# A change to a kernel

A Trainium2 kernel in raw Bass for eight cores. Each change is traced through the code before it is run; then its result is given, and at the end why.

## The inputs

From the reference program:

~~~python
kernel_name = 'mk_decoder_preln_d1_seqx_r2_50cb2d'
~~~

The reference program's inputs, by name, type and shape, before any split over the cores:

~~~text
x: float32 [2, 2048, 512]
ctx_768: float32 [2, 128, 384]
L0_attn_ln1_w: float32 [512]
L0_attn_ln2_w: float32 [512]
L0_attn_time_decay: float32 [512]
L0_attn_time_first: float32 [512]
L0_attn_time_mix_k: float32 [512]
L0_attn_time_mix_v: float32 [512]
L0_attn_time_mix_r: float32 [512]
L0_attn_W_key: float32 [512, 512]
L0_attn_W_value: float32 [512, 512]
L0_attn_W_recept: float32 [512, 512]
L0_attn_W_out: float32 [512, 512]
L0_attn_time_mix_k2: float32 [512]
L0_attn_time_mix_r2: float32 [512]
L0_attn_W_key2: float32 [512, 2048]
L0_attn_W_value2: float32 [2048, 512]
L0_attn_W_recept2: float32 [512, 512]
L0_xattn_Wq: float32 [512, 1024]
L0_xattn_Wk: float32 [384, 1024]
L0_xattn_Wv: float32 [384, 1024]
L0_xattn_Wo: float32 [1024, 512]
L0_xattn_bo: float32 [512]
L0_ffn_w_gate: float32 [2048, 512]
L0_ffn_w_up: float32 [2048, 512]
L0_ffn_w_down: float32 [512, 2048]
~~~

## The kernel

This version passes the check below. Parts that the changes do not touch are left out, as marked.

~~~python
import numpy as np
import concourse.bass as bass
from concourse import mybir
ALU = mybir.AluOpType
ACT = mybir.ActivationFunctionType
F32 = mybir.dt.float32
F32R = mybir.dt.float32r
BF16 = mybir.dt.bfloat16
AX_X = mybir.AxisListType.X
CORES = 8
P = 128
D = 512
KT = D // P
SEQS = 2
SEQ = 2048
PER_SEQ = CORES // SEQS
OWN = SEQ // PER_SEQ
TT = OWN // P
HALO = 2
CH = 512
PRE = (SEQ - OWN) // CH
ROWS = PRE * CH + HALO + OWN
HEADS = 16
# ... lines 24 to 28 left out
PAIRS = HEADS // 2
# ... lines 30 to 33 left out
IT = INNER // P
NI = INNER // D
EPS_LN = 1e-5
EPS_RMS = 1e-6
CLIP = 20.0
E_CLIP = 485165195.40979
E_UNCLIP = 2.061153622438558e-09
MAGIC = 1.5 * 2.0 ** 23
FLOOR = 1e-5
SCALE = DH ** -0.5
N = [CH] * PRE + [HALO + OWN // 2, OWN // 2]
CHUNKS = len(N)
START = [sum(N[:c]) for c in range(CHUNKS)]
TILES = [list(range(KT * c, KT * c + KT)) for c in range(PRE)] + [[12, 13, 14], [15, 16]]
NTILES = 17
FIRST_OWN_TILE = 12
COLUMN = [[P * i for i in range(KT)]] * PRE + [[0, HALO, HALO + P], [0, P]]
OUT_COLUMN = {0: (PRE, 0), 1: (PRE, HALO), 2: (PRE, HALO + P), 3: (PRE + 1, 0), 4: (PRE + 1, P)}
SHARES = [2, 2, 2, 3, 3]
SPLITS = [KT * s for s in SHARES]
# ... lines 54 to 71 left out
def wait(eng, sem, value):
    if value > 0:
        eng.wait_ge(sem, value)
def build_program(nc, t):
# ... lines 76 to 88 left out
    ident = small("ident", [P, P])
# ... lines 90 to 96 left out
    nothing = small("nothing", [P, 1])
# ... lines 98 to 161 left out
    cmx_hi, at = fixed("cm_x_hi", [P, KT, OWN], F32R, at)
    cmx_lo, at = fixed("cm_x_lo", [P, KT, OWN], F32R, at)
    k0 = at
    k_hi, k_lo = [None, None], [None, None]
    for i in range(2):
        k_hi[i], at = fixed(f"cm_k_hi{i}", [P, KT, OWN], F32R, at)
        k_lo[i], at = fixed(f"cm_k_lo{i}", [P, KT, OWN], F32R, at)
    rl, at = fixed("cm_rl", [P, 2, OWN], F32, at)
    cm_hT, mx_at = fixed("cm_hT", [P, KT, OWN + 1], F32, k0)
    cm_mx = [fixed(f"cm_mx{i}", [P, OWN], F32, mx_at + i * OWN * 4)[0] for i in range(3)]
    cm_mx += [fixed(f"cm_mx{i + 3}", [P, OWN], F32, at - 2 * OWN * 4 + i * OWN * 4)[0] for i in range(2)]
    assert mx_at + 3 * OWN * 4 <= k0 + 2 * KT * OWN * 4
    CMX = len(cm_mx)
    kv0 = at
    kb_hi, at = fixed("xa_kb_hi", [P, PAIRS, 2, KEYS], F32R, kv0)
    kb_lo, at = fixed("xa_kb_lo", [P, PAIRS, 2, KEYS], F32R, at)
    vb_hi, at = fixed("xa_vb_hi", [P, PAIRS, 2, P], F32R, at)
    vb_lo, kv_end = fixed("xa_vb_lo", [P, PAIRS, 2, P], F32R, at)
    at = work
    xa_xl, _ = fixed("xa_xl", [P, TT, D], F32, at)
    E, at = fixed("xa_E", [P, SLOTS, GH, KEYS], F32, at)
    xx0 = at
    xa_hi, at = fixed("xa_x_hi", [P, KT, OWN], F32R, xx0)
    xa_lo, at = fixed("xa_x_lo", [P, KT, OWN], F32R, at)
    q_hi, at = fixed("xa_q_hi", [P, PAIRS, OWN], F32R, at)
    q_lo, at = fixed("xa_q_lo", [P, PAIRS, OWN], F32R, at)
# ... lines 188 to 191 left out
    xqT, at = fixed("ff_xqT", [P, KT, OWN], BF16, at)
    S, at = fixed("ff_S", [P, 2, D], F32, at)
# ... lines 194 to 197 left out
    ps = nc.alloc_psum_tensor("ps", [P, 8, D], F32).ap()
# ... lines 199 to 202 left out
    K, V, R, O, KEY0, CK, REC, KEY1, VAL0, KEY2, VAL1, KEY3, VAL2, VAL3, CV, Q0, Q1, O0, O1 = range(19)
    KEY = [KEY0, KEY1, KEY2, KEY3]
    VAL = [VAL0, VAL1, VAL2, VAL3]
    source = {K: cols_panel(t["w_key"], 0), V: cols_panel(t["w_value"], 0), R: cols_panel(t["w_recept"], 0),
              O: cols_panel(t["w_out"], 0), REC: cols_panel(t["w_recept2"], 0),
              Q0: cols_panel(t["w_q"], 0), Q1: cols_panel(t["w_q"], 1),
              O0: rows_panel(t["w_o"], 0), O1: rows_panel(t["w_o"], 1)}
# ... lines 210 to 212 left out
    split_order = [K, V, R, O, KEY0, REC, KEY1, VAL0, KEY2, VAL1, KEY3, VAL2, VAL3, Q0, Q1, O0, O1]
    place_in_order = {n: i for i, n in enumerate(split_order)}
# ... lines 215 to 220 left out
    for i, n in enumerate(split_order[2:5]):
        stream += [("w", n), ("m", i)]
    stream += [("m", i) for i in range(3, MAGS_TM)] + [("w", n) for n in (REC, KEY1, VAL0, KEY2)]
    AFTER_KEY = [[("m", 6)], [("w", VAL1)], [("w", KEY3)], [("w", VAL2)], [("m", 7)], [("w", VAL3)], [("m", 8)],
                 [("m", 9)], [("m", 10)], [("m", 11)], [("w", Q0)], [("w", Q1), ("w", O0)]]
    stream += [e for es in AFTER_KEY for e in es] + [("w", O1)]
    assert len(stream) == len(split_order) + 3 * NI and len(AFTER_KEY) == IT - KT
    stream += [("f", i) for i in range(3 * NI)]
    raw_at = {e: i for i, e in enumerate(stream)}
    FF_AFTER = [CV, Q0, Q1]
# ... lines 231 to 235 left out
    for i, p_at in enumerate((ring0 + ff_slot[2] * SLOT, xx0)):
        p_hi[i], p_at = fixed(f"xa_p_hi{i}", [P, GH, OWN], F32R, p_at)
        p_lo[i], _ = fixed(f"xa_p_lo{i}", [P, GH, OWN], F32R, p_at)
    ctx_k, _ = fixed("xa_ctx_k", [P, CT, HEADS * DH], F32, ring0 + (CK % RING) * SLOT)
    ctx_v, _ = fixed("xa_ctx_v", [P, CT, HEADS * DH], F32, ring0 + (CV % RING) * SLOT)
# ... lines 241 to 255 left out
    mag_done, total_done, mean_done = sem("mag_done"), sem("total_done"), sem("mean_done")
# ... lines 257 to 279 left out
    rec_done, gate_done = sem("rec_done"), sem("gate_done")
    val_done, gv_done, x1_done = sem("val_done"), sem("gv_done"), sem("x1_done")
    kv_zeroed, ctx_done, kv_hi_done, kv_done = sem("kv_zeroed"), sem("ctx_done"), sem("kv_hi_done"), sem("kv_done")
    xa_stats, xa_scales, xa_norm_done = sem("xa_stats"), sem("xa_scales"), sem("xa_norm_done")
    xa_T_done, xa_hi_done, xa_lo_done = sem("xa_T_done"), sem("xa_hi_done"), sem("xa_lo_done")
    q_done, qhi_done, qlo_done = sem("q_done"), sem("qhi_done"), sem("qlo_done")
# ... lines 286 to 289 left out
    ff_stats, ff_scales, ff_norm_done = sem("ff_stats"), sem("ff_scales"), sem("ff_norm_done")
    xscale, xround, xq_done = sem("xscale"), sem("xround"), sem("xq_done")
    xqT_ready, xqT_done = sem("xqT_ready"), sem("xqT_done")
    g_done, u_done, silu_done, prod_done = sem("g_done"), sem("u_done"), sem("silu_done"), sem("prod_done")
    hmag, hfloor, hscale, hround = sem("hmag"), sem("hfloor"), sem("hscale"), sem("hround")
    hq_done, hT_ready, hT2_done = sem("hq_done"), sem("hT_ready"), sem("hT2_done")
# ... lines 296 to 302 stand in the diff
    LNW, DECAY, FIRST, MIXES = 0, 1, 2, 3
    LNW2, MIXES2 = 6, 7
    def bank(i):
        return ps[:, i, :]
    def tm_pT(c, k):
        if c == CHUNKS - 1:
            return ps[:, k // 2, k % 2 * N[c]:(k % 2 + 1) * N[c]]
        return ps[:, (0, 1, 6, 7)[k], 0:N[c]]
    pK = [bank(2), bank(3)]
    pV = ps[:, 4:6, :]
    pR = bank(6)
    pOut = [bank(i) for i in (7, 0, 1, 2, 3)]
    cm_halo = bank(4)
    cm_pT = [bank(i) for i in (5, 0, 1, 7)]
    cm_pK = [bank(4), bank(3)]
    cm_pR = [bank(5), bank(7)]
# ... lines 319 to 325 stand in the diff
    pW = [bank(0), bank(1)]
    xa_out = [bank(i) for i in (4, 3, 2, 7)]
    pG = [bank(0), bank(1)]
    pU = [bank(4), bank(3)]
    ff_pT = [bank(i).bitcast(BF16).rearrange("p (a n) -> p a n", n=P) for i in (5, 6)]
# ... lines 331 to 337 stand in the diff
        return x[:, o:o + n]
    def mx_part(c, n):
        return mx[:, n * N[c]:(n + 1) * N[c]]
    def ek_pair(c, h):
        n, o = N[c], 2 * h * N[c] if c >= PRE else 0
        return ek[:, o:o + 2 * n].rearrange("p (m n) -> p m n", m=2)
# ... lines 344 to 348 left out
    with nc.Block() as block:
        @block.sync
        def _(sp):
            x = t["x"]
            def load_x(c):
                s = c % 2
                wait(sp, T_done, KT * (c - 1))
# ... lines 356 to 398 left out
            sp.wait_ge(*panel_used[CK - RING])
# ... lines 400 to 402 left out
            sp.dma_start(x_own[:, :, :], x[r0:r0 + OWN, :].rearrange("(t p) f -> p t f", p=P)).then_inc(own_in, 16)
# ... lines 404 to 407 left out
            sp.wait_ge(*panel_used[CV - RING])
# ... lines 409 to 416 left out
        def _(pool):
# ... lines 418 to 424 left out
            g.memset(ident[:, :], 0.0).then_inc(ident_done, 1)
            pool.wait_ge(ident_done, 1)
            g.affine_select(out=ident[:, :], in_=ident[:, :], compare_op=ALU.not_equal, fill=1.0,
# ... lines 428 to 430 left out
            g.tensor_copy(identb[:, :], ident[:, :]).then_inc(ident_done, 1)
# ... lines 432 to 434 left out
            def tm_scales(c):
                tl = slice(TILES[c][0], TILES[c][-1] + 1)
# ... lines 437 to 440 left out
                link.mark(g.tensor_scalar(s[4], var, 1.0 + EPS_RMS, EPS_RMS * EPS_LN, ALU.mult, ALU.add))
                link.mark(g.tensor_tensor(s[5], zero[:, 0:n], m, ALU.subtract))
# ... lines 443 to 445 left out
                g.tensor_tensor(s[3], s[2], s[5], ALU.mult).then_inc(scale_done, 1)
                if c >= PRE:
# ... lines 448 to 451 left out
                    link.mark(g.tensor_tensor(s[1], s[5], s[0], ALU.mult))
            def tm_layernorm(c):
                link.settle()
                for i, tile in enumerate(TILES[c]):
                    g.tensor_scalar(xt[:, tile - FIRST_OWN_TILE, :], xi[:, c % 2, i, :], sc[:, 0, tile:tile + 1],
                                    sc[:, 1, tile:tile + 1], ALU.mult, ALU.add).then_inc(xn_done, 1)
# ... lines 458 to 461 left out
            def tm_gated(c, h):
                pair = 2 * (c - PRE) + h
                pool.wait_ge(num_done, pair + 1)
                for m in range(2):
                    pool.wait_ge(recip_y, 2 * pair + m + 1)
                    y = num[c - PRE][:, 2 * h + m, 0:N[c]]
                    g.tensor_tensor(y, y, den[h][:, m, 0:N[c]], ALU.mult).then_inc(y_done, 1)
            def tm_y_low(c, h):
                for m in range(2):
                    k = 2 * h + m
                    pool.wait_ge(yhi_done, KT * (c - PRE) + k + 1)
                    g.tensor_tensor(y_lo[c - PRE][:, k, 0:N[c]], num[c - PRE][:, k, 0:N[c]],
                                    y_hi[c - PRE][:, k, 0:N[c]].bitcast(F32), ALU.subtract).then_inc(ylo_done, 1)
# ... lines 475 to 526 left out
            def quantised(i):
# ... lines 528 to 530 left out
                else:
                    pool.wait_ge(pv_done, PAIRS - 2)
# ... lines 533 to 543 left out
            for u in range(UNITS):
                pool.wait_ge(recip_done, u + 1)
                e = E[:, u % SLOTS, :, :]
                g.tensor_tensor(e, e, sm[:, u % SLOTS, :].unsqueeze(2).broadcast_to([P, GH, KEYS]),
                                ALU.mult).then_inc(prob_done, 1)
# ... lines 549 to 553 left out
            def round_x(tt):
                pool.wait_ge(xround, tt + 1)
                g.tensor_scalar(xq[:, tt, :], ff_xl[:, tt, :], 1.0, -MAGIC, ALU.mult, ALU.add).then_inc(xq_done, 1)
# ... lines 557 to 561 left out
            for tt in range(TT):
# ... lines 563 to 565 left out
                for n in range(2 if tt < TT - 1 else 1):
                    pool.wait_ge(hround, 2 * tt + n + 1)
                    wait(pool, hT_ready, 2 * (tt - 2) + n + 1)
# ... lines 569 to 572 left out
        def _(act):
# ... lines 574 to 577 left out
            s.activation(ew[:, :], ew[:, :], ACT.Exp, scale=-1.0).then_inc(ew_done, 1)
            def weight_high(n):
                i = raw_at[("w", n)]
                act.wait_ge(raw_in[i % RAW], 16 * (i // RAW + 1))
                if n >= RING:
                    act.wait_ge(*panel_used[n - RING])
                s.activation(w_hi[n % RING][:, :, :], raw[i % RAW][:, :, :], ACT.Copy).then_inc(hi_done, 1)
            def tm_normalise(c):
                act.wait_ge(scale_done, c + 1)
                for i, tile in enumerate(TILES[c]):
# ... lines 588 to 591 left out
                    s.activation(xi[:, c % 2, i, :], xi[:, c % 2, i, :], ACT.Identity, bias=sc[:, 3, tile:tile + 1],
                                 scale=sc[:, 2, tile:tile + 1]).then_inc(hp_done, 1)
            def tm_transposed(c):
                n = N[c]
                if c:
                    act.wait_ge(mx_done, SPLIT0[c])
                    s.activation(hT[:, :, 0], hT[:, :, N[c - 1]], ACT.Copy).then_inc(shift_done, 1)
# ... lines 599 to 604 left out
                for k in range(KT):
                    act.wait_ge(T_done, KT * c + k + 1)
                    s.activation(hT[:, k, 1:n + 1], tm_pT(c, k), ACT.Copy,
                                 scale=vec[:, LNW, k:k + 1]).then_inc(hT_done, 1)
                    tm_part(c, k)
            def tm_part(c, n):
                i, k = n // KT, n % KT
                s.activation(mx_part(c, n), tm_pT(c, k), ACT.Copy,
                             scale=gain[:, i, k:k + 1]).then_inc(part_done, 1)
# ... lines 614 to 616 left out
            def tm_highs(c, i):
                done = [k_done, v_done, r_done][i]
                for k in range(KT):
                    n = i * KT + k
                    act.wait_ge(mx_done, SPLIT0[c] + n + 1)
                    if k == 0:
                        if i < 2:
                            wait(act, done, KT * c)
# ... lines 625 to 628 left out
                    s.activation(x_part(x_hi, c, i, k), mx_part(c, n), ACT.Copy).then_inc(xhi_done, 1)
# ... lines 630 to 639 left out
            def tm_receptance(c, m):
                if c >= PRE:
                    act.wait_ge(r_done, KT * (c - PRE) + m + 1)
                    s.activation(er[m // 2][:, m % 2, 0:N[c]], pR[:, 0:N[c]], ACT.Exp,
                                 scale=-1.0).then_inc(er_done, 1)
# ... lines 645 to 649 left out
            def tm_y_high(c, h):
                for m in range(2):
                    k = 2 * h + m
                    act.wait_ge(y_done, KT * (c - PRE) + k + 1)
                    s.activation(y_hi[c - PRE][:, k, 0:N[c]], num[c - PRE][:, k, 0:N[c]], ACT.Copy).then_inc(yhi_done, 1)
            tm_normalise(0)
            weight_high(K)
            tm_transposed(0)
            tm_highs(0, 0)
            weight_high(V)
# ... lines 660 to 664 left out
            for c in range(CHUNKS - 1):
# ... lines 666 to 677 left out
                if not own:
                    weight_high(next(weights))
# ... lines 680 to 710 left out
            weight_high(REC)
            for gi, (a, b) in enumerate(CM_GROUPS):
                act.wait_ge(cm_scales, 4 * (gi + 1))
                for j in range(a, b):
                    s.activation(cm_hp[:, j, :], xt[:, j, :], ACT.Copy,
                                 scale=cm_sc[:, 0, j:j + 1]).then_inc(cm_hp_done, 1)
            def cm_part(n):
                wait(act, cm_xlo_done, n - CMX + 1)
                s.activation(cm_mx[n % CMX][:, :], cm_pT[n % KT], ACT.Copy,
                             scale=gain[:, 3 + n // KT, n % KT:n % KT + 1]).then_inc(cm_part_done, 1)
            def cm_high(n):
                act.wait_ge(cm_mx_done, n + 1)
                dest = cmx_hi if n < KT else k_hi[1]
                s.activation(dest[:, n % KT, :], cm_mx[n % CMX][:, :], ACT.Copy).then_inc(cm_xhi_done, 1)
            for n in range(KT + 2):
                if n < KT:
                    act.wait_ge(cm_T_done, n + 1)
                    s.activation(cm_hT[:, n, 1:OWN + 1], cm_pT[n], ACT.Copy,
                                 scale=vec[:, LNW2, n:n + 1]).then_inc(cm_hT_done, 1)
# ... lines 730 to 734 left out
            def kv_high(part):
                act.wait_ge(kv_zeroed, 2 * part + 2)
                for b in range(2):
                    act.wait_ge(ctx_done, 2 * part + b + 1)
                    for hi, _, src in context_blocks(part, b, ctx_banks[part][b], kb_hi, kb_lo, vb_hi, vb_lo):
                        s.activation(hi, src, ACT.Copy).then_inc(kv_hi_done, 1)
            def cm_k_high(m):
                act.wait_ge(sq_done, m + 1)
                if m == KT:
                    act.wait_ge(rec_done, TT)
                if m >= 2 * KT and m % KT == 0:
                    act.wait_ge(*panel_used[VAL[m // KT - 2]])
                s.activation(k_hi[m // KT % 2][:, m % KT, :], rl[:, m % 2, :], ACT.Copy).then_inc(khi_done, 1)
            for n in range(KT, 2 * KT):
                cm_high(n)
            weight_high(KEY1)
            weight_high(VAL0)
            for m in range(IT):
                cm_k_high(m)
                for kind, n in AFTER_KEY[m - KT] if m >= KT else ():
                    weight_high(n) if kind == "w" else magnitudes(n)
                if m == KT - 1:
                    act.wait_ge(base_done, TT)
                    for tt in range(TT):
                        act.wait_ge(rec_done, tt + 1)
                        s.activation(gate[:, tt, :], cm_pR[tt % 2], ACT.Sigmoid).then_inc(gate_done, 1)
                        if tt == 1:
# ... lines 762 to 780 stand in the diff
                    act.wait_ge(pT_done, u - SLOTS + 1)
                for h in range(GH):
                    ins = s.activation(E[:, u % SLOTS, h, :], pS[u % 4][:, h, :], ACT.Exp,
                                       bias=nm[:, u % SLOTS, h:h + 1], accum_out=sm[:, u % SLOTS, h:h + 1])
                ins.then_inc(exp_done, 1)
            def p_high(u):
                gq, tt = u // TT, u % TT
                act.wait_ge(pT_done, u + 1)
                if u == 0:
                    act.wait_ge(*panel_used[Q1])
                if tt == 0:
                    wait(act, pv_done, 2 * (gq - 1))
                s.activation(p_hi[gq % 2][:, :, tt * P:(tt + 1) * P], pP[u % 2], ACT.Copy).then_inc(phi_done, 1)
            def o_high(i):
                act.wait_ge(pv_done, i + 1)
                s.activation(q_hi[:, i, :], pW[i % 2], ACT.Copy).then_inc(ohi_done, 1)
            def raise_late(i):
                j = raw_at[("f", i)]
                w = raw[j % RAW][:, :, :]
                act.wait_ge(raw_in[j % RAW], 16 * (j // RAW + 1))
# ... lines 801 to 808 stand in the diff
                if u < UNITS:
                    exponentials(u)
                elif u == UNITS:
                    s.activation(nothing[:, :], zero[:, 0:1], ACT.Silu)
                if 0 <= u - LAG < UNITS:
                    p_high(u - LAG)
# ... lines 815 to 818 left out
            def ff_normalise(tt):
                act.wait_ge(ff_scales, 4 * (tt + 1))
                s.activation(ff_xl[:, tt, :], xt[:, 1 + tt, :], ACT.Identity, bias=ln_sc[:, 1, 1, tt:tt + 1],
                             scale=ln_sc[:, 1, 0, tt:tt + 1]).then_inc(ff_norm_done, 1)
            def ff_scale_x(tt):
                act.wait_ge(xscale, XSC * (tt + 1))
                s.activation(ff_xl[:, tt, :], ff_xl[:, tt, :], ACT.Identity, bias=magic[:, :],
                             scale=xs[:, 2, tt:tt + 1]).then_inc(xround, 1)
# ... lines 827 to 833 left out
            def silu(tt, n):
                i = NI * tt + n
                act.wait_ge(g_done, i + 1)
                wait(act, prod_done, i - 1)
                s.activation(S[:, n % 2, :], pG[n % 2], ACT.Silu, scale=xs[:, 3, tt:tt + 1]).then_inc(silu_done, 1)
            def scale_h(tt):
                act.wait_ge(hscale, 4 * (tt + 1))
                for n in range(2 if tt < TT - 1 else 1):
                    hs_ = slice(n * INNER // 2, (n + 1) * INNER // 2)
                    s.activation(G[:, tt % 2, hs_], G[:, tt % 2, hs_], ACT.Identity, bias=magic[:, :],
                                 scale=hs[:, tt % 2, 2:3]).then_inc(hround, 1)
            def take_h(tt):
                for n in range(2 if tt < TT - 1 else 1):
                    act.wait_ge(hT_ready, 2 * tt + n + 1)
                    if n == 0:
                        wait(act, down_done, tt)
                    s.activation(hT2[:, n * IT // 2:(n + 1) * IT // 2, :], pH[n], ACT.Copy).then_inc(hT2_done, 1)
# ... lines 851 to 862 left out
        def _(dve):
# ... lines 864 to 867 left out
            v.tensor_tensor(gain[:, 0:3, :], vec[:, MIXES:MIXES + 3, :],
                            vec[:, LNW:LNW + 1, :].broadcast_to([P, 3, KT]), ALU.mult).then_inc(tables_done, 1)
            v.tensor_tensor(gain[:, 3:5, :], vec[:, MIXES2:MIXES2 + 2, :],
                            vec[:, LNW2:LNW2 + 1, :].broadcast_to([P, 2, KT]), ALU.mult).then_inc(tables_done, 1)
            v.tensor_scalar(rest[:, 0:3, :], vec[:, MIXES:MIXES + 3, :], -1.0, 1.0, ALU.mult,
                            ALU.add).then_inc(tables_done, 1)
            v.tensor_scalar(rest[:, 3:5, :], vec[:, MIXES2:MIXES2 + 2, :], -1.0, 1.0, ALU.mult,
                            ALU.add).then_inc(tables_done, 1)
            stat = Chain(dve, stats)
            def tm_statistics(c):
# ... lines 878 to 885 left out
                for i, tile in enumerate(TILES[c]):
                    stat.mark(v.bn_aggr(mv[:, tile, :], st[:, i, :]))
                assert stat.k == stats_after(c)
            def weight_low(n):
                i = raw_at[("w", n)]
                dve.wait_ge(hi_done, place_in_order[n] + 1)
                v.tensor_tensor(w_lo[n % RING][:, :, :], raw[i % RAW][:, :, :],
                                w_hi[n % RING][:, :, :].bitcast(F32), ALU.subtract).then_inc(lo_done, 1)
            def tm_mix(c, parts):
                wait(dve, shift_done, c)
                for n in parts:
# ... lines 897 to 899 left out
                    v.scalar_tensor_tensor(out=a, in0=hT[:, k, 0:N[c]], scalar=rest[:, i, k:k + 1], in1=a,
                                           op0=ALU.mult, op1=ALU.add).then_inc(mx_done, 1)
            def tm_lows(c, i):
                for n in range(i * KT, i * KT + KT):
                    dve.wait_ge(xhi_done, SPLIT0[c] + n + 1)
                    xh, xl = (x_part(b, c, i, n % KT) for b in (x_hi, x_lo))
                    v.tensor_tensor(xl, mx_part(c, n), xh.bitcast(F32), ALU.subtract).then_inc(xlo_done, 1)
            steps = Chain(dve, wkv)
            def tm_recurrence(c, h):
                n, own = N[c], c >= PRE
                g = KT * c + 2 * h + 2
                ms = slice(2 * h, 2 * h + 2)
# ... lines 912 to 915 left out
                if own:
                    wait(dve, num_done, pairs)
# ... lines 918 to 926 left out
                steps.mark(v.tensor_scalar(e[:, :, 0:HALO], e[:, :, 0:HALO], real[:, c:c + 1], None, ALU.mult))
                dve.wait_ge(v_done, g)
                if own:
                    nu, dn = num[c - PRE][:, ms, 0:n], den[h][:, :, 0:n]
                    steps.settle(1)
                    steps.mark(v.tensor_tensor(nu, et, pV[:, :, 0:n], ALU.mult))
# ... lines 933 to 944 left out
                if own:
                    steps.settle(2)
                    wait(dve, y_done, 2 * (pairs - 1))
# ... lines 948 to 982 left out
            for c in range(CHUNKS):
# ... lines 984 to 999 left out
                if c < PRE:
                    weight_low(next(weights))
# ... lines 1002 to 1015 left out
            weight_low(REC)
            dve.wait_ge(cm_halo_T_done, 1)
            v.tensor_tensor(cm_hT[:, :, 0], cm_halo.rearrange("p (k n) -> p k n", k=KT)[:, :, HALO - 1],
                            vec[:, LNW2, :], ALU.mult).then_inc(cm_shift_done, 1)
            dve.wait_ge(cm_shift_done, 1)
            def cm_low(n):
                dve.wait_ge(cm_xhi_done, n + 1)
                hi, lo = (cmx_hi, cmx_lo) if n < KT else (k_hi[1], k_lo[1])
                v.tensor_tensor(lo[:, n % KT, :], cm_mx[n % CMX][:, :], hi[:, n % KT, :].bitcast(F32),
                                ALU.subtract).then_inc(cm_xlo_done, 1)
            def cm_mix(n):
# ... lines 1027 to 1030 left out
                v.scalar_tensor_tensor(out=a, in0=cm_hT[:, k, 0:OWN], scalar=rest[:, 3 + n // KT, k:k + 1], in1=a,
                                       op0=ALU.mult, op1=ALU.add).then_inc(cm_mx_done, 1)
# ... lines 1033 to 1041 left out
            def kv_low(part):
                for b in range(2):
                    dve.wait_ge(kv_hi_done, 4 * part + 2 * b + 2)
                    for hi, lo, src in context_blocks(part, b, ctx_banks[part][b], kb_hi, kb_lo, vb_hi, vb_lo):
                        v.tensor_tensor(lo, src, hi.bitcast(F32), ALU.subtract).then_inc(kv_done, 1)
            def cm_relu(m):
# ... lines 1048 to 1055 left out
                v.tensor_tensor(r, r, r, ALU.mult).then_inc(sq_done, 1)
            def cm_k_low(m):
                dve.wait_ge(khi_done, m + 1)
                i = m // KT % 2
                v.tensor_tensor(k_lo[i][:, m % KT, :], rl[:, m % 2, :], k_hi[i][:, m % KT, :].bitcast(F32),
                                ALU.subtract).then_inc(klo_done, 1)
            for m in range(IT):
# ... lines 1063 to 1068 left out
                if m == 1:
                    weight_low(KEY1)
                if m == 2:
                    weight_low(VAL0)
                if m == KT:
                    weight_low(KEY2)
                for kind, n in AFTER_KEY[m - 1 - KT] if m > KT else ():
                    if kind == "w":
                        weight_low(n)
# ... lines 1078 to 1081 left out
                if m == KT - 1:
                    kv_low(0)
# ... lines 1084 to 1087 left out
            weight_low(Q1)
            dve.wait_ge(total_done, 3)
            mlink.mark(v.tensor_scalar(mean[:, :, 0], pMean[:, 0:3], 1.0 / (D * INNER), FLOOR, ALU.mult, ALU.max))
            mlink.settle()
            mlink.mark(v.tensor_scalar(mean[:, :, 2], mean[:, :, 0], 1.0 / 127.0, None, ALU.mult))
            v.reciprocal(mean[:, :, 1], mean[:, :, 0]).then_inc(mean_done, 1)
            weight_low(O0)
# ... lines 1095 to 1103 left out
            for tt in range(TT):
                dve.wait_ge(val_done, tt + 1)
                dve.wait_ge(gate_done, tt + 1)
                v.tensor_tensor(cm_acc[tt], gate[:, tt, :], cm_acc[tt], ALU.mult).then_inc(gv_done, 1)
                dve.wait_ge(base_done, tt + 1)
                dve.wait_ge(gv_done, tt + 1)
                v.tensor_tensor(xt[:, 1 + tt, :], xt[:, 1 + tt, :], cm_acc[tt], ALU.add).then_inc(x1_done, 1)
                for a, b in LN_GROUPS:
                    if b == tt + 1:
                        dve.wait_ge(x1_done, b)
                        ln_statistics(0, range(a, b), xa_stat)
            def quantise_up(i):
                j = raw_at[("f", i)]
                w = raw[j % RAW][:, :, :]
                dve.wait_ge(raw_in[j % RAW], 16 * (j // RAW + 1))
                dve.wait_ge(mean_done, 1)
                v.tensor_scalar(w, w, mean[:, i // NI, 1:2], MAGIC, ALU.mult, ALU.add).then_inc(up_done, 1)
            def quantise_clamp(i):
                w = raw[raw_at[("f", i)] % RAW][:, :, :]
                if i < 2 * NI:
                    dve.wait_ge(up_done, i + 1)
# ... lines 1125 to 1141 stand in the diff
                v.reciprocal(sm[:, u % SLOTS, :], sm[:, u % SLOTS, :]).then_inc(recip_done, 1)
            def p_low(u):
                cols = slice(u % TT * P, (u % TT + 1) * P)
                b = u // TT % 2
                dve.wait_ge(phi_done, u + 1)
                v.tensor_tensor(p_lo[b][:, :, cols], pP[u % 2], p_hi[b][:, :, cols].bitcast(F32),
                                ALU.subtract).then_inc(plo_done, 1)
            def o_low(i):
                dve.wait_ge(ohi_done, i + 1)
                v.tensor_tensor(q_lo[:, i, :], pW[i % 2], q_hi[:, i, :].bitcast(F32),
                                ALU.subtract).then_inc(olo_done, 1)
            def maxima(u):
                dve.wait_ge(s_done, u + 1)
                if u >= SLOTS:
# ... lines 1156 to 1165 stand in the diff
            maxima(0)
            for u in range(STEPS + 1):
                if u + 1 < UNITS:
                    maxima(u + 1)
                if 1 <= u <= UNITS:
                    reciprocals(u - 1)
                if 0 <= u - LAG - 1 < UNITS:
                    p_low(u - LAG - 1)
                if u in FFQ_STEPS:
                    quantise_up(FFQ_EARLY + FFQ_STEPS.index(u))
                if u - 1 in FFQ_STEPS:
                    quantise_clamp(FFQ_EARLY + FFQ_STEPS.index(u - 1))
                if u in SPLIT:
                    o_low(SPLIT[u])
                if u - 1 in LATE_STEPS:
                    quantise_clamp(2 * NI + LATE_STEPS.index(u - 1))
# ... lines 1182 to 1189 left out
            def x_scales(tt):
# ... lines 1191 to 1197 left out
                xchain.mark(v.tensor_scalar(a[3], a[0], mean[:, 0, 2:3], None, ALU.mult))
                xchain.mark(v.tensor_scalar(a[4], a[0], mean[:, 1, 2:3], None, ALU.mult))
                xchain.settle(2)
                xchain.mark(v.tensor_scalar(a[2], a[1], 127.0, None, ALU.mult))
# ... lines 1202 to 1208 left out
            quantise_clamp(2 * NI + 2)
# ... lines 1210 to 1212 left out
            quantise_clamp(2 * NI + 3)
            residual(3)
            def product(tt, n):
# ... lines 1216 to 1218 left out
                if n == 0:
                    wait(dve, hq_done, 2 * (tt - 1))
                v.scalar_tensor_tensor(out=G[:, tt % 2, n * D:(n + 1) * D], in0=pU[n % 2],
                                       scalar=xs[:, 4, tt:tt + 1], in1=S[:, n % 2, :],
                                       op0=ALU.mult, op1=ALU.mult).then_inc(prod_done, 1)
# ... lines 1224 to 1227 left out
            def h_scales(tt):
                b = [hs[:, tt % 2, n:n + 1] for n in range(4)]
                dve.wait_ge(hmag, NI * (tt + 1))
                wait(dve, hscale, 4 * tt)
# ... lines 1232 to 1236 left out
                v.tensor_scalar(b[3], b[0], mean[:, 2, 2:3], None, ALU.mult).then_inc(hscale, 1)
                dve.wait_ge(hscale, 4 * tt + 3)
                v.tensor_scalar(b[2], b[1], 127.0, None, ALU.mult).then_inc(hscale, 1)
            half_cols = slice(INNER // 2, INNER)
            def last_half():
# ... lines 1242 to 1244 left out
                v.tensor_scalar(h, h, hs[:, tt % 2, 2:3], MAGIC, ALU.mult, ALU.add).then_inc(last_round, 1)
                dve.wait_ge(last_round, 1)
                dve.wait_ge(hT_ready, 2 * (tt - 1))
                v.tensor_scalar(hq[:, tt % 2, half_cols], h, 1.0, -MAGIC, ALU.mult, ALU.add).then_inc(last_hq, 1)
# ... lines 1249 to 1252 left out
            def mlp_residual(tt):
                dve.wait_ge(down_done, tt + 1)
                r = xt[:, 1 + tt, :]
                v.scalar_tensor_tensor(out=r, in0=pD, scalar=hs[:, tt % 2, 3:4], in1=r,
                                       op0=ALU.mult, op1=ALU.add).then_inc(y2_done, 1)
# ... lines 1258 to 1279 left out
        def _(pe):
            mm = nc.tensor.matmul
            transpose = nc.tensor.transpose
            pe.wait_ge(ident_done, 3)
            def tm_transposes(c):
                tiles = TILES[c]
                pe.wait_ge(hp_done, tiles[-1] + 1)
                wait(pe, part_done, SPLIT0[c])
                if c == CHUNKS - 1:
                    pe.wait_ge(hT_done, KT * c)
                for k in range(KT):
                    for i, tile in enumerate(tiles):
# ... lines 1292 to 1295 left out
            def tm_project(c, m, i, out, signal):
                cols = slice(m * P, (m + 1) * P)
# ... lines 1298 to 1308 left out
            def tm_keys(c, m):
# ... lines 1310 to 1312 left out
                wait(pe, ek_done, g - 1)
                wait(pe, ekt_done, g - KT * PRE - 1)
# ... lines 1315 to 1323 left out
            def tm_receptance(c, m):
# ... lines 1325 to 1327 left out
                wait(pe, er_done, KT * (c - PRE) + m)
# ... lines 1329 to 1369 left out
            def context(part, b):
                if part == 0:
                    for i in range(4):
                        m = 4 * b + i
                        for k in range(CT):
                            ins = mm(ctx_banks[0][b][:, i * KEYS:(i + 1) * KEYS],
                                     ctx_k[:, k, m * P:(m + 1) * P], cT[:, k, :], start=k == 0, stop=k == CT - 1)
                else:
                    for k in range(CT):
                        ins = mm(ctx_banks[1][b], cT[:, k, :], ctx_v[:, k, b * D:(b + 1) * D], start=k == 0,
                                 stop=k == CT - 1)
                ins.then_inc(ctx_done, 1)
# ... lines 1382 to 1386 left out
            context(0, 0)
# ... lines 1388 to 1390 left out
            def cm_transposes(a, b):
                pe.wait_ge(cm_hp_done, b)
                for k in range(KT):
                    for j in range(max(a, 1), b):
                        ins = transpose(cm_pT[k][:, (j - 1) * P:j * P], cm_hp[:, j, k * P:(k + 1) * P], ident[:, :])
# ... lines 1396 to 1399 left out
            for k in range(KT):
                ins = transpose(cm_halo[:, k * P:(k + 1) * P], cm_hp[:, 0, k * P:(k + 1) * P], ident[:, :])
# ... lines 1402 to 1406 left out
            context(0, 1)
            def cm_key_hi(wh, wl, m, k):
                cols = slice(m % KT * P, (m % KT + 1) * P)
                for w in (wh, wl):
                    mm(cm_pK[m % 2], w[:, k, cols], cmx_hi[:, k, :], start=k == 0 and w is wh, stop=False)
            def cm_key_lo(wh, m, k):
                cols = slice(m % KT * P, (m % KT + 1) * P)
                return mm(cm_pK[m % 2], wh[:, k, cols], cmx_lo[:, k, :], start=False, stop=k == KT - 1)
# ... lines 1415 to 1428 left out
            def cm_keys(n, first=0):
                pe.wait_ge(lo_done, place_in_order[KEY[n]] + 1)
                wh, wl = w_hi[KEY[n] % RING], w_lo[KEY[n] % RING]
                for m in range(KT * n + first, KT * n + KT):
                    wait(pe, relu_done, m - 1)
# ... lines 1434 to 1438 left out
            def cm_receptance():
                pe.wait_ge(lo_done, place_in_order[REC] + 1)
                pe.wait_ge(cm_xlo_done, 2 * KT)
                pe.wait_ge(cm_part_done, 2 * KT)
                wh, wl = w_hi[REC % RING], w_lo[REC % RING]
                for tt in range(TT):
                    wait(pe, gate_done, tt - 1)
                    i = 0
                    cols = slice(tt * P, (tt + 1) * P)
                    for k in range(KT):
                        for a, w in ((k_hi[1], wh), (k_lo[1], wh), (k_hi[1], wl)):
                            ins = mm(cm_pR[tt % 2], a[:, k, cols], w[:, k, :], start=i == 0, stop=i == 3 * KT - 1)
                            i += 1
                    ins.then_inc(rec_done, 1)
            def cm_values(n):
# ... lines 1454 to 1459 left out
                for tt in range(TT):
                    if n == 3 and tt == 2:
                        pe.wait_ge(consts_done, 1)
                        pe.wait_ge(sums_done, 3)
                        for i in range(3):
                            mm(pMean[:, i:i + 1], ones[:, :], sums[:, i, 4:5], start=True,
                               stop=True).then_inc(total_done, 1)
                    cols = slice(tt * P, (tt + 1) * P)
                    for k in range(KT):
# ... lines 1469 to 1471 left out
                        for i, (a, w) in enumerate(((kh, wh), (kl, wh), (kh, wl))):
                            ins = mm(cm_acc[tt], a[:, k, cols], w[:, k, :], start=m == 0 and i == 0,
# ... lines 1474 to 1479 left out
            cm_keys(0, 2)
            cm_receptance()
            cm_keys(1)
            cm_values(0)
            cm_keys(2)
            cm_values(1)
# ... lines 1486 to 1534 stand in the diff
                    for n, (q, kb) in enumerate(((q_hi, kb_hi), (q_lo, kb_hi), (q_hi, kb_lo))):
                        ins = mm(pS[u % 4][:, 2 * p:2 * p + 2, :], q[:, i, cols], kb[:, i, :, :],
                                 start=n == 0, stop=n == 2)
                ins.then_inc(s_done, 1)
            def probabilities(u):
                pe.wait_ge(prob_done, u + 1)
                wait(pe, plo_done, u - 1)
                for h in range(GH):
                    ins = transpose(pP[u % 2][:, h, :], E[:, u % SLOTS, h, :], ident[:, :])
                ins.then_inc(pT_done, 1)
            def weighted(i):
                gq, p = i // 2, i % 2
                pe.wait_ge(plo_done, TT * (gq + 1))
                wait(pe, olo_done, i - 1)
                n = 0
                for h in range(2):
                    for vb, pr in ((vb_hi, p_hi), (vb_lo, p_hi), (vb_hi, p_lo)):
                        ins = mm(pW[p], vb[:, i, h, :], pr[gq % 2][:, 2 * p + h, :], start=n == 0, stop=n == 5)
                        n += 1
                ins.then_inc(pv_done, 1)
            def output(tt, pairs):
                cols = slice(tt * P, (tt + 1) * P)
                for i in pairs:
                    pe.wait_ge(olo_done, i + 1)
                    w = O0 if i < KT else O1
                    wh, wl = w_hi[w % RING], w_lo[w % RING]
                    for n, (a, ww) in enumerate(((q_hi, wh), (q_lo, wh), (q_hi, wl))):
                        ins = mm(xa_out[tt], a[:, i, cols], ww[:, i % KT, :], start=i == 0 and n == 0,
# ... lines 1563 to 1570 stand in the diff
            for u in range(STEPS):
                if 0 <= u - LAG < UNITS:
                    probabilities(u - LAG)
                if u + 2 < UNITS:
                    scores(u + 2)
                if u in WEIGHTED:
                    weighted(WEIGHTED[u])
                if u == UNITS + LAG - 1:
                    pe.wait_ge(lo_done, place_in_order[O1] + 1)
# ... lines 1580 to 1583 left out
            output(0, range(PAIRS - 2, PAIRS))
            output(1, range(PAIRS - 2, PAIRS))
            output(2, range(PAIRS))
            def transpose_x(tt):
                pe.wait_ge(xq_done, tt + 1)
                pe.wait_ge(plo_done, UNITS)
                wait(pe, xqT_done, tt - 1)
# ... lines 1591 to 1595 left out
            def gate_up(tt, n):
                if n == 0:
                    pe.wait_ge(xqT_done, tt + 1)
                if tt == 0 and n == 0:
                    pe.wait_ge(quant_done, 2 * NI)
                    pe.wait_ge(olo_done, PAIRS)
                    pe.wait_ge(x2_done, 2)
                i = NI * tt + n
                cols, ns = slice(tt * P, (tt + 1) * P), slice(n * D, (n + 1) * D)
                wait(pe, silu_done, i - 1)
                for k in range(KT):
                    ins = mm(pG[n % 2], xqT[:, k, cols], wg[:, k, ns], start=k == 0, stop=k == KT - 1)
                ins.then_inc(g_done, 1)
                wait(pe, prod_done, i - 1)
                for k in range(KT):
                    ins = mm(pU[n % 2], xqT[:, k, cols], wu[:, k, ns], start=k == 0, stop=k == KT - 1)
                ins.then_inc(u_done, 1)
            def transpose_h(tt):
                for n in range(2):
# ... lines 1615 to 1619 left out
                    wait(pe, hT2_done, 2 * tt + n - 1)
# ... lines 1621 to 1624 left out
            def down(tt):
                wait(pe, y2_done, tt)
                pe.wait_ge(x2_done, 3)
                pe.wait_ge(quant_done, 3 * NI)
                for k in range(IT):
# ... lines 1630 to 1633 left out
                    ins = mm(pD, hT2[:, k, :], wd[:, k, :], start=k == 0, stop=k == IT - 1)
                ins.then_inc(down_done, 1)
            transpose_x(0)
            output(3, range(PAIRS))
# ... lines 1638 to 1650 left out
def context_blocks(part, b, bank, kb_hi, kb_lo, vb_hi, vb_lo):
    blocks = []
    pairs = slice(4 * b, 4 * b + 4)
    for h in range(2):
        rows = slice(h * DH, (h + 1) * DH)
        if part == 0:
            src = bank[rows, :].rearrange("p (m n) -> p m n", n=KEYS)
            blocks.append((kb_hi[rows, pairs, h, :], kb_lo[rows, pairs, h, :], src))
        else:
            src = bank.rearrange("p (m n) -> p m n", n=P)[:, :, rows]
# ... lines 1661 to 1665 left out
WEIGHTED = {TT * (i // 2 + 1) + LAG + 1 + i % 2: i for i in range(PAIRS)}
SPLIT = {u + (2 if i < PAIRS - 2 else 1): i for u, i in WEIGHTED.items()}
# ... lines 1668 to 1675 left out
def kernel(**inputs):
# ... lines 1677 to 1702 left out
    context = np.asarray(inputs["ctx_768"])
    in_maps = []
    for core in range(CORES):
# ... lines 1706 to 1721 left out
~~~

## The check

Each version is built for the chip and then run in the instruction-level simulator with its race detector on. The run must end, and the outputs must be finite and agree with the reference within bounds. A version can fail by a data race, a semaphore race, a deadlock, NaN or inf, wrong values, a read of memory that it has not written, or a refusal by the build. The simulator fills memory that was never written with NaN and refuses most reads of bytes that still belong to an earlier tile. The race detector takes semaphore waits and drains, with what follows from them, as order. Queue order serves between TensorE's matmuls and transposes, except in the row-tile case below; on another engine it does not order a compute instruction's write after an earlier compute instruction's read, whatever the distance. It also counts as data races, when nothing orders them, two engines on one PSUM bank and 32-partition quadrant, reads included; two matmuls from different row tiles of one tiling mode into one bank and quadrant; and two Pool instructions in which different Q7 cores both read or both write the same 16 partitions, the cores being counted from each operand's start partition. A wait on an engine's compute instruction covers its earlier compute instructions. Most reads of SBUF or PSUM bytes last written under another tensor's name are refused, padding included.

## Change 1, to the kernel above

~~~diff
--- before.py
+++ after.py
@@ -41,6 +41,7 @@
 MAGIC = 1.5 * 2.0 ** 23
 FLOOR = 1e-5
 SCALE = DH ** -0.5
+HALF = OWN // 2
 N = [CH] * PRE + [HALO + OWN // 2, OWN // 2]
 CHUNKS = len(N)
 START = [sum(N[:c]) for c in range(CHUNKS)]
@@ -296,7 +297,7 @@
     down_done, y2_done = sem("down_done"), sem("y2_done")
     last_round, last_hq, last_hT = sem("last_round"), sem("last_hq"), sem("last_hT")
     panel_used = {K: (k_done, KT * CHUNKS), V: (v_done, KT * CHUNKS), R: (r_done, 2 * KT), O: (out_done, OUTS),
-                  CK: (ctx_done, 2), REC: (rec_done, TT), CV: (ctx_done, 4), Q0: (q_done, KT), Q1: (q_done, PAIRS)}
+                  CK: (ctx_done, 2), REC: (rec_done, TT), CV: (ctx_done, 4), Q0: (q_done, PAIRS + KT), Q1: (q_done, 2 * PAIRS)}
     for n in range(4):
         panel_used[KEY[n]] = (key_done, KT * (n + 1))
         panel_used[VAL[n]] = (part_val_done, n + 1) if n < 3 else (val_done, TT)
@@ -319,7 +320,7 @@
     cm_acc = [bank(i) for i in (0, 1, 2, 7)]
     ctx_banks = [[bank(6), bank(2)], [bank(5), bank(6)]]
     pMean = bank(6)
-    xa_pT = [bank(i) for i in (4, 3, 0, 1)]
+    xa_pT = [[bank(i)[:, n * HALF:(n + 1) * HALF] for i in (4, 3, 0, 1)] for n in range(2)]
     pQ = [bank(2), bank(7)]
     pS = [bank(i).rearrange("p (h n) -> p h n", h=GH) for i in (4, 3, 2, 7)]
     pP = [bank(i).rearrange("p (h n) -> p h n", h=GH) for i in (5, 6)]
@@ -331,7 +332,7 @@
     pH = [bank(i).bitcast(BF16).rearrange("p (a n) -> p a n", n=P) for i in (5, 6)]
     pD = bank(2)
     CM_GROUPS = [(0, 3), (3, 4), (4, 5)]
-    LN_GROUPS = [(0, 3), (3, 4)]
+    LN_GROUPS = [(0, 2), (2, 4)]
     def x_part(x, c, i, k):
         n = N[c]
         o = [k * n, KT * CH + k * n, (KT + k) * n if k < KT - 1 else KT * CH + KT * n][i]
@@ -762,19 +763,21 @@
                             kv_high(0)
                     weight_high(KEY2)
             s.activation(nothing[:, :], zero[:, 0:1], ACT.Exp)
-            for gi, (a, b) in enumerate(LN_GROUPS):
-                act.wait_ge(xa_scales, 4 * (gi + 1))
-                for tt in range(a, b):
+            def xa_normalise(half_):
+                act.wait_ge(xa_scales, 4 * (half_ + 1))
+                for tt in range(*LN_GROUPS[half_]):
                     s.activation(xa_xl[:, tt, :], xt[:, 1 + tt, :], ACT.Identity, bias=ln_sc[:, 0, 1, tt:tt + 1],
                                  scale=ln_sc[:, 0, 0, tt:tt + 1]).then_inc(xa_norm_done, 1)
-            for k in range(KT):
-                act.wait_ge(xa_T_done, k + 1)
-                s.activation(xa_hi[:, k, :], xa_pT[k], ACT.Copy).then_inc(xa_hi_done, 1)
-            weight_high(O1)
-            kv_high(1)
-            def q_high(i):
-                act.wait_ge(q_done, i + 1)
-                s.activation(q_hi[:, i, :], pQ[i % 2], ACT.Copy, scale=SCALE).then_inc(qhi_done, 1)
+            def xa_high(half_):
+                for k in range(KT):
+                    act.wait_ge(xa_T_done, KT * half_ + k + 1)
+                    s.activation(xa_hi[:, k, half_ * HALF:(half_ + 1) * HALF], xa_pT[half_][k],
+                                 ACT.Copy).then_inc(xa_hi_done, 1)
+            def q_high(half_, i):
+                j = PAIRS * half_ + i
+                act.wait_ge(q_done, j + 1)
+                s.activation(q_hi[:, i, half_ * HALF:(half_ + 1) * HALF], pQ[j % 2][:, 0:HALF], ACT.Copy,
+                             scale=SCALE).then_inc(qhi_done, 1)
             def exponentials(u):
                 act.wait_ge(max_done, u + 1)
                 if u >= SLOTS:
@@ -801,8 +804,19 @@
                 act.wait_ge(mean_done, 1)
                 s.activation(w, w, ACT.Identity, bias=magic[:, :],
                              scale=mean[:, i // NI, 1:2]).then_inc(late_up, 1)
+            xa_normalise(0)
+            xa_high(0)
+            xa_normalise(1)
+            q_high(0, 0)
+            q_high(0, 1)
+            xa_high(1)
+            q_high(0, 2)
+            weight_high(O1)
+            kv_high(1)
+            for i in range(3, PAIRS):
+                q_high(0, i)
             for i in range(PAIRS):
-                q_high(i)
+                q_high(1, i)
             for u in range(STEPS + 1):
                 if u in SPLIT and u < STEPS - 2:
                     o_high(SPLIT[u])
@@ -1125,17 +1139,18 @@
                 else:
                     dve.wait_ge(late_up, i - 2 * NI + 1)
                 v.tensor_scalar(w, w, MAGIC - 1.0, MAGIC + 1.0, ALU.max, ALU.min).then_inc(clamp_done, 1)
-            quantise_up(0)
-            quantise_clamp(0)
-            for k in range(KT):
-                dve.wait_ge(xa_hi_done, k + 1)
-                v.tensor_tensor(xa_lo[:, k, :], xa_pT[k], xa_hi[:, k, :].bitcast(F32),
-                                ALU.subtract).then_inc(xa_lo_done, 1)
-            weight_low(O1)
-            def q_low(i):
-                dve.wait_ge(qhi_done, i + 1)
-                v.scalar_tensor_tensor(out=q_lo[:, i, :], in0=pQ[i % 2], scalar=SCALE,
-                                       in1=q_hi[:, i, :].bitcast(F32), op0=ALU.mult,
+            def xa_low(half_):
+                cols = slice(half_ * HALF, (half_ + 1) * HALF)
+                for k in range(KT):
+                    dve.wait_ge(xa_hi_done, KT * half_ + k + 1)
+                    v.tensor_tensor(xa_lo[:, k, cols], xa_pT[half_][k], xa_hi[:, k, cols].bitcast(F32),
+                                    ALU.subtract).then_inc(xa_lo_done, 1)
+            def q_low(half_, i):
+                cols = slice(half_ * HALF, (half_ + 1) * HALF)
+                j = PAIRS * half_ + i
+                dve.wait_ge(qhi_done, j + 1)
+                v.scalar_tensor_tensor(out=q_lo[:, i, cols], in0=pQ[j % 2][:, 0:HALF], scalar=SCALE,
+                                       in1=q_hi[:, i, cols].bitcast(F32), op0=ALU.mult,
                                        op1=ALU.subtract).then_inc(qlo_done, 1)
             def reciprocals(u):
                 dve.wait_ge(exp_done, u + 1)
@@ -1156,10 +1171,20 @@
                     dve.wait_ge(exp_done, u - SLOTS + 1)
                 v.tensor_reduce(nm[:, u % SLOTS, :], pS[u % 4], AX_X, ALU.max, negate=True).then_inc(max_done, 1)
             mlink.settle()
+            xa_low(0)
+            q_low(0, 0)
+            q_low(0, 1)
+            xa_low(1)
+            q_low(0, 2)
+            quantise_up(0)
+            weight_low(O1)
+            quantise_clamp(0)
+            for i in range(3, PAIRS):
+                q_low(0, i)
+                if i == 3:
+                    kv_low(1)
             for i in range(PAIRS):
-                q_low(i)
-                if i == 0:
-                    kv_low(1)
+                q_low(1, i)
                 if i in FFQ_QUERIES:
                     quantise_up(FFQ_QUERIES.index(i) + 1)
                     quantise_clamp(FFQ_QUERIES.index(i) + 1)
@@ -1486,49 +1511,50 @@
             cm_keys(3)
             cm_values(2)
             cm_values(3)
-            def xa_transposes(a, b):
+            def xa_transposes(half_):
+                a, b = LN_GROUPS[half_]
                 pe.wait_ge(xa_norm_done, b)
                 for k in range(KT):
                     for tt in range(a, b):
-                        ins = transpose(xa_pT[k][:, tt * P:(tt + 1) * P], xa_xl[:, tt, k * P:(k + 1) * P], ident[:, :])
-                    if b == TT:
-                        ins.then_inc(xa_T_done, 1)
+                        ins = transpose(xa_pT[half_][k][:, (tt - a) * P:(tt - a + 1) * P],
+                                        xa_xl[:, tt, k * P:(k + 1) * P], ident[:, :])
+                    ins.then_inc(xa_T_done, 1)
             pe.wait_ge(cv_in, 16)
-            for b in range(2):
-                if b:
-                    pe.wait_ge(mean_done, 1)
-                context(1, b)
+            context(1, 0)
             pe.wait_ge(relu_done, IT)
             pe.wait_ge(x1_done, 2)
-            for a, b in LN_GROUPS:
-                xa_transposes(a, b)
-            def queries(i):
+            xa_transposes(0)
+            pe.wait_ge(mean_done, 1)
+            context(1, 1)
+            def queries(half_, i):
+                j = PAIRS * half_ + i
                 q = Q0 if i < KT else Q1
                 wh, wl = w_hi[q % RING], w_lo[q % RING]
                 if i % KT == 0:
                     pe.wait_ge(lo_done, place_in_order[q] + 1)
-                if i < 2:
+                if j < 2:
                     pe.wait_ge(x1_done, TT)
-                wait(pe, qlo_done, i - 1)
+                wait(pe, qlo_done, j - 1)
+                tokens = slice(half_ * HALF, (half_ + 1) * HALF)
                 cols = slice(i % KT * P, (i % KT + 1) * P)
                 n = 0
                 for k in range(KT):
                     if i == 0:
-                        pe.wait_ge(xa_lo_done, k + 1)
+                        pe.wait_ge(xa_lo_done, KT * half_ + k + 1)
                     for w, a in ((wh, xa_hi), (wl, xa_hi), (wh, xa_lo)):
-                        ins = mm(pQ[i % 2], w[:, k, cols], a[:, k, :], start=n == 0, stop=n == 3 * KT - 1)
+                        ins = mm(pQ[j % 2][:, 0:HALF], w[:, k, cols], a[:, k, tokens], start=n == 0, stop=n == 3 * KT - 1)
                         n += 1
                 ins.then_inc(q_done, 1)
             def scores(u):
                 gq, tt = u // TT, u % TT
                 if tt == 0:
-                    pe.wait_ge(qlo_done, 2 * gq + 2)
+                    pe.wait_ge(qlo_done, PAIRS + 2 * gq + 2)
                 if u == 0:
                     pe.wait_ge(kv_done, 8)
-                    pe.wait_ge(xa_lo_done, KT)
+                    pe.wait_ge(xa_lo_done, 2 * KT)
                 wait(pe, exp_done, u - 3)
                 if u in (2, 3):
-                    pe.wait_ge(qlo_done, PAIRS + u - 3)
+                    pe.wait_ge(qlo_done, 2 * PAIRS + u - 3)
                 cols = slice(tt * P, (tt + 1) * P)
                 for p in range(2):
                     i = 2 * gq + p
@@ -1563,8 +1589,14 @@
                                  stop=i == PAIRS - 1 and n == 2)
                 if PAIRS - 1 in pairs:
                     ins.then_inc(xo_done, 1)
+            queries(0, 0)
+            queries(0, 1)
+            pe.wait_ge(xa_lo_done, KT)
+            xa_transposes(1)
+            for i in range(2, PAIRS):
+                queries(0, i)
             for i in range(PAIRS):
-                queries(i)
+                queries(1, i)
             scores(0)
             scores(1)
             some = range(PAIRS - 2)
~~~

### Trace

1. Hunks in order.
 - `HALF = OWN // 2` = 256 is added at module level.
 - `panel_used[Q0]` becomes q_done 12 and `panel_used[Q1]` becomes q_done 16.
 - `xa_pT` becomes two lists of half-bank views over banks 4, 3, 0, 1.
 - `LN_GROUPS` becomes (0,2),(2,4).
 - ACT: `xa_normalise`, `xa_high` and `q_high` take a half; the call order is rewritten, with `weight_high(O1)` and `kv_high(1)` after `q_high(0, 2)`.
 - DVE: `xa_low` and `q_low` take a half; `quantise_up(0)`, `weight_low(O1)` and `quantise_clamp(0)` move later; `kv_low(1)` follows `q_low(0, 3)`.
 - PE: `xa_transposes(half_)` signals for each half; `context(1, 1)` moves after the first transposes; `queries` and `scores` get new counts; the calls are reordered.

2. Shapes. OWN = 2048/4 = 512, TT = 4, KT = 4, HEADS = 16, PAIRS = 8. Half 0 holds tt 0,1 in token columns 0:256 and half 1 holds tt 2,3 in columns 256:512. In `xa_transposes(1)`, `(tt - a) * P` gives 0 and 128 inside the view of columns 256:512. `xa_hi[:, k, 256:512]` receives the same tokens. The query output `pQ[j % 2][:, 0:HALF]` is 1 KiB, inside one bank, with a moving operand of 256. All eight q_hi rows get both halves before the scores. The shapes agree.

3. Does the first transpose overwrite live PSUM? Banks 4 and 3 were cm_pK, closed by `pe.wait_ge(relu_done, IT)`. Banks 0 and 1 were cm_acc[0] and cm_acc[1]; DVE reads them before x1_done 2, and PE waits for 2. Banks 2 and 7 (cm_acc[2], cm_acc[3]) are touched first by queries j = 0 and 1, both behind `x1_done, TT`.

4. `context(1, 0)` writes bank 5, and `context(1, 1)` writes bank 6, which holds pMean. DVE reads pMean before mean_done, and `pe.wait_ge(mean_done, 1)` still stands before the second call. mean_done is raised ahead of DVE's x1 loop, so it asks for nothing later. ctx_done still reaches 4.

5. Does half 1 reuse a bank still being read? The banks are the same although the columns differ, and the Trainium skill's PSUM page says that disjoint columns still collide. PE waits `xa_lo_done, KT` before `xa_transposes(1)`. Four xa_low(0) reads are then finished, each having waited for its ACT read through xa_hi_done. For k = 0 of half 1, T_done 5 lets ACT read bank 4 while PE writes bank 3. DVE takes bank 4 only after hi_done 5, when ACT has left. Last trip: T_done 8, hi_done 8, lo_done 8. No engine pair shares a bank.

6. Query ring. j = 0 raises q_done 1, q_high(0,0) waits 1, q_low(0,0) waits qhi_done 1. j = 2 on bank 2 waits qlo_done 1; j = 8 waits qlo_done 7, covering j = 6; j = 15 waits 14, covering j = 13. ACT on one bank and DVE on the other never meet. For half 1, `i == 0` waits xa_lo_done 5..8 before reading columns 256:512.

7. Can the new order deadlock?
 - PE: T(0), context, q(0,0), q(0,1), T(1), q(0,2)...
 - ACT: norm 0, high 0, norm 1, qh 0, qh 1, high 1, qh 2, O1, kv, qh 3...
 - DVE: low 0, ql 0, ql 1, low 1, ql 2, quantise_up(0), O1 low, clamp, ql 3, kv low...

 T(1) needs xa_norm_done 4, which ACT gives before q_high(0,0); its scales follow DVE's x1 loop, already past. q(0,2) needs only qlo_done 1, and q(0,3) needs 2. ACT's O1 conversion needs no query. DVE's quantise_up(0) still precedes the O1 low split, as before. kv_low(1) needs kv_hi_done 8, issued on ACT before q_high(0,3). Every wait points backwards.

8. Panel release. Q0 serves i = 0..3 in both halves, last at j = 11, so 12 is exact; Q1's last is j = 15, so 16. The old count of 4 would have freed Q0 early. During DVE's q_low(1,i), q_done has advanced by eight more than in the old q_low(i). `p_high(0)` waits Q1's 16, and PE issues all 16 before any probabilities.

9. Scores. For gq = 0, qlo_done 10 covers j = 8 and 9; for gq = 3 it is 16. u = 0 and 1 use banks 4 and 3, after xa_lo_done 8. u = 2 on bank 2 waits 15, whose last reader is j = 14; u = 3 on bank 7 waits 16, last reader j = 15. kv_done 8 is two parts of four. These counts match.

10. Early SBUF writes. ACT writes xa_xl[0:2] after x1_done 2 instead of 3, while PE may run cm_values(3) at tt = 2. Could xa_xl lie over the k buffers? The old code wrote three xa_xl rows after x1_done 3 with tt = 3 still reading columns of every k row, so such an overlap would have raced already. xa_hi is written after an xa_T_done that PE raises behind all cm_values matmuls, and those complete in order.

11. A narrower question remains. xa_high(0) may now run while DVE still reads gate[2] and gate[3] or works on xt; before, xa_T_done implied x1_done 4. xt is a separate live buffer. The address of `gate` is in left-out lines, so no overlap is shown. q_hi is written only after q_done 1, behind x1_done 4, and is safe either way.

12. `LN_GROUPS` also drives DVE: at tt = 1, `ln_statistics(0, range(0,2))` waits x1_done 2, and at tt = 3 it waits 4. ACT expects four xa_scales per group, 4 and 8, still two groups. The bodies of the statistics and of the Pool scales are left out; the printed users take a and b from the list.

13. Accumulation. Each query group starts with `n == 0` and no other group opens in its bank before the twelve matmuls end. Transposes accumulate nothing, so clearing bank bits at half 1 harms no sum. SBUF gains no buffer.

14. Weighing. No printed line gives a fault. The riskiest new access is PE's transpose of half 1 into banks 4, 3, 0, 1, closed by `pe.wait_ge(xa_lo_done, KT)`. What remains is doubt about the unseen placement of gate and the unseen statistics counts. The forecast is that the version passes.

Verdict before the run: it passes the check (chance of passing: 80 in 100).

### Result

The version passed the check.

## Why change 1 passed

A near version failed with a data race:

~~~text
PsumBankConflict: PSUM bank conflict (core 0): Activation READ(ps) and the earlier PE WRITE(ps) both use PSUM bank 4, partitions 0-31, and nothing orders them: the earlier instruction is PE instruction #1190 and engine Activation is only synchronized with PE instructions through #1188.
Prior Instruction I-3986 :  PE Matmult out=[dt.float32@ps_set+2432:[[4096, 128], [1, 128]]] in=[dt.float32@ident_49_set:[[128, 128], [1, 128]], dt.float32@xa_xl_131_set+640:[[2048, 128], [1, 128]]] start_tensor_calc=True stop_tensor_calc=True is_transpose=True tile_size=(128, 128) tile_position=(0, 0)  update:S[xa_T_done]++1
[cut]
~~~

From that version to this one:

~~~diff
--- before.py
+++ after.py
@@ -42,4 +42,5 @@
 FLOOR = 1e-5
 SCALE = DH ** -0.5
+HALF = OWN // 2
 N = [CH] * PRE + [HALO + OWN // 2, OWN // 2]
 CHUNKS = len(N)
@@ -320,5 +321,5 @@
     ctx_banks = [[bank(6), bank(2)], [bank(5), bank(6)]]
     pMean = bank(6)
-    xa_pT = [[ps[:, i, n * P * TT // 2:(n + 1) * P * TT // 2] for i in pair for n in range(2)] for pair in ((4, 3), (0, 1))]
+    xa_pT = [[bank(i)[:, n * HALF:(n + 1) * HALF] for i in (4, 3, 0, 1)] for n in range(2)]
     pQ = [bank(2), bank(7)]
     pS = [bank(i).rearrange("p (h n) -> p h n", h=GH) for i in (4, 3, 2, 7)]
@@ -333,5 +334,4 @@
     CM_GROUPS = [(0, 3), (3, 4), (4, 5)]
     LN_GROUPS = [(0, 2), (2, 4)]
-    HALF = OWN // 2
     def x_part(x, c, i, k):
         n = N[c]
@@ -1523,4 +1523,5 @@
             context(1, 0)
             pe.wait_ge(relu_done, IT)
+            pe.wait_ge(x1_done, 2)
             xa_transposes(0)
             pe.wait_ge(mean_done, 1)
@@ -1591,5 +1592,5 @@
             queries(0, 0)
             queries(0, 1)
-            pe.wait_ge(x1_done, 2)
+            pe.wait_ge(xa_lo_done, KT)
             xa_transposes(1)
             for i in range(2, PAIRS):
~~~

The easiest place to break is the reuse of PSUM banks 4, 3, 0 and 1 by the split transposes. `xa_pT` gives each `k` its own bank and uses a column half only to separate the token halves. Within a half, PE fills the bank of `k + 1` while Activation reads the bank of `k`. Vector enters a bank only after `xa_hi_done` for it. Both halves share all four banks, so `pe.wait_ge(xa_lo_done, KT)` before `xa_transposes(1)` makes four Vector reads, each behind its Activation read, finish first.

The near version built half 0 from banks 4 and 3 only, with `k` = 0 and `k` = 1 both in bank 4. Its message names a PE write at `ps_set+2432`. That is 2048 + 384: bank 4, column 384, from `xa_xl` offset 640 = 512 + 128, so `tt` = 1 and `k` = 1. Activation was synchronized through #1188 and PE was at #1190. By count, #1188 is the last transpose of `k` = 0, whose `xa_T_done` releases the read (likely `xa_high(0)`). The columns differ but the bank does not. The message decides by bank and quadrant, and the Trainium skill's PSUM page states the same hazard for disjoint columns. The listing that gives each `k` a bank removes that pair. The new layout without the `xa_lo_done` wait is not run.

On a chip. No chip run of this version is shown, and a pass in the simulator leaves that open.

The trace in hindsight. The forecast was right. Step 5 decided it: it asked whether disjoint columns are enough, took the bank rule, and closed the reuse with `xa_lo_done, KT`. One sentence of step 2 is false as written: "All eight q_hi rows get both halves before the scores." `scores(0)` waits only for `qlo_done` 10, and PE's last query had waited for 14, so rows 6 and 7 of half 1 can still be pending then. They are covered by the count of 16 that step 9 gives for gq = 3, so the forecast is not touched. It did not spell out that each `k` of one half has a bank of its own, though its k = 0 case uses that: bank 4 read, bank 3 written. Step 7's "ACT's O1 conversion needs no query" rested on the left-out value of `RING`; the pass shows no deadlock there. Steps 11 and 12 left open the address of `gate` and the bodies of the statistics and Pool scales; the pass settles these for the simulator. Step 10 argued from the old code's narrower overlap (writes after `x1_done` 3, now after 2), and no race was reported.

To carry over. When a PSUM transpose or matmul pipeline is split into halves, map every view to its bank: views that one engine reads while PE fills the next must lie in different banks or 32-partition quadrants, and a bank and quadrant shared by both halves needs a wait that covers its last reader.
